# Two transformer layers with lag attention, softmax attention and routed experts

A Trainium2 kernel in raw Bass, and a series of changes to it. Each change is traced through the code, then its result is given.

The kernel runs two layers over 16 batches of 256 tokens, with `g.x` kept in SBUF between phases. `spectra`, `lags` and `mix` form layer 0's attention from spectra and a softmax over lags. In `mix`, a `Routing` object also normalises each batch, picks two experts per token and scatters the rows to `g.routed`, which `experts` then reads tile by tile. Each engine runs its own loop, mostly through `skewed`, which keeps several batches in flight at different stages. Counting semaphores such as `spec_ready`, `rank_done` and `seen_ready`, raised once per batch, order the engines, together with two-slot buffers such as `xr[p]` and `spec[p]`.

## The inputs

The reference program's inputs, by name, type and shape:

~~~text
x: float32 [16, 256, 256]
ctx_1024: float32 [16, 256, 256]
g_xattn: float32 [2]
g_ffn: float32 [2]
L0_xattn_Wq: float32 [256, 256]
L0_xattn_bq: float32 [256]
L0_xattn_Wk: float32 [256, 256]
L0_xattn_bk: float32 [256]
L0_xattn_Wv: float32 [256, 256]
L0_xattn_bv: float32 [256]
L0_xattn_Wo: float32 [256, 256]
L0_xattn_bo: float32 [256]
L0_ffn_Wg: float32 [8, 256]
L0_ffn_W1: float32 [8, 512, 256]
L0_ffn_b1: float32 [8, 512]
L0_ffn_W2: float32 [8, 512, 256]
L0_ffn_b2: float32 [8, 512]
L0_ffn_W3: float32 [8, 256, 512]
L0_ffn_b3: float32 [8, 256]
L1_xattn_Wq: float32 [256, 256]
L1_xattn_Wk: float32 [256, 256]
L1_xattn_Wv: float32 [256, 256]
L1_xattn_Wo: float32 [256, 256]
L1_ffn_router_w: float32 [256, 8]
L1_ffn_router_b: float32 [8]
L1_ffn_sw1: float32 [256, 512]
L1_ffn_sb1: float32 [512]
L1_ffn_sw2: float32 [512, 256]
L1_ffn_sb2: float32 [256]
L1_ffn_ew1: float32 [8, 256, 512]
L1_ffn_eb1: float32 [8, 512]
L1_ffn_ew2: float32 [8, 512, 256]
L1_ffn_eb2: float32 [8, 256]
~~~

## The kernel

This version passes the check below. Parts that the changes do not touch are left out, as marked.

~~~python
from contextlib import ExitStack
import numpy as np
import concourse.bass as bass
from concourse import mybir
P = 128
B, S, D = 16, 256, 256
H, C = 16, 16
KD = D // P
TOK = B * S
NTT = TOK // P
E, F = 8, 512
KF = F // P
TOPK, LAGS = 2, 5
NT = 2 * TOK // P + E
REGION = TOK + P
EPS = 1e-5
GROUP = P // H
HALF = TOK // P // 2
LOWEST, TAKEN = -3.0e38, -3.2e38
f32 = mybir.dt.float32
bf16 = mybir.dt.bfloat16
i32 = mybir.dt.int32
u32 = mybir.dt.uint32
ALU = mybir.AluOpType
ACT = mybir.ActivationFunctionType
AX = mybir.AxisListType.X
ds = bass.ds
class Memory:
# ... lines 29 to 34 left out
    def sb(self, name, shape, dt=f32):
        return self.stack.enter_context(self.nc.sbuf_tensor("sb_" + name, shape, dt))
    def bank(self, name, shape=(P, 512), dt=f32):
        return self.stack.enter_context(self.nc.psum_tensor(name, list(shape), dt))
    def sem(self, name):
        return self.stack.enter_context(self.nc.semaphore(name))
# ... lines 41 to 56 left out
def active(step, stage, count=B):
    return not isinstance(step, int) or 0 <= step - stage < count
def skewed(engine, depth, body, count=B):
    first = depth + depth % 2
    for step in range(first):
        body(step, step % 2)
    with engine.Fori(first // 2, count // 2) as j:
        for p in range(2):
            body(j * 2 + p, p)
    for step in range(count, count + depth):
        body(step, step % 2)
def filled(n, parity, inc):
    return n * (inc // 2) + inc - parity * (inc // 2)
def bc(ap, axis, n):
    shape = list(ap.shape)
    shape[axis] = n
    return ap.broadcast_to(shape)
# ... lines 74 to 79 left out
def spectra(nc, io, g):
    with Memory(nc) as m:
# ... lines 82 to 113 left out
        def _(sp):
            sp.dma_start(g.dft[:], rows(io["dft"])).then_inc(consts_in, 16)
            sp.dma_start(wq[:], rows(io["L0_xattn_Wq"])).then_inc(consts_in, 16)
            sp.dma_start(wkv[:, :, 0:D], rows(io["L0_xattn_Wk"])).then_inc(consts_in, 16)
            sp.dma_start(wkv[:, :, D:2 * D], rows(io["L0_xattn_Wv"])).then_inc(consts_in, 16)
            sp.wait_ge(zeroed, 1)
            for n, name in enumerate(("L0_xattn_bq", "L0_xattn_bk", "L0_xattn_bv")):
                sp.dma_start(bias0[0:1, n * D:(n + 1) * D],
                             io[name].rearrange("(a n) -> a n", a=1)).then_inc(consts_in, 16)
            with sp.Fori(0, B // 2) as j:
                for p in range(2):
                    b = j * 2 + p
                    sp.wait_ge(cf_done, b + 1)
                    sp.dma_start(ctx_in[p][:], io["ctx"][:, ds(b * KD, KD), :]).then_inc(in_loaded[p], 16)
                    sp.dma_start(g.x[:, ds(b * KD, KD), :], io["x"][:, ds(b * KD, KD), :])\
                        .then_inc(in_loaded[p], 16)
            sp.dma_start(g.icorr[:], rows(io["icorr"])).then_inc(g.later_in, 16)
            sp.dma_start(g.iout[:], rows(io["iout"])).then_inc(g.later_in, 16)
            sp.dma_start(g.wo0[:], rows(io["L0_xattn_Wo"])).then_inc(g.later_in, 16)
            sp.dma_start(g.router0[:], rows(io["L0_ffn_Wg"])).then_inc(g.later_in, 16)
            sp.dma_start(g.bo[:], over_partitions(io["L0_xattn_bo"], D)).then_inc(g.later_in, 16)
            sp.dma_start(g.gates[:, 0:2], over_partitions(io["g_xattn"], 2)).then_inc(g.later_in, 16)
            sp.dma_start(g.gates[:, 2:4], over_partitions(io["g_ffn"], 2)).then_inc(g.later_in, 16)
            for e in range(E - 1):
                load_expert0(sp, io, g, e)
        @block.gpsimd
        def _(pool):
# ... lines 141 to 175 left out
            def scale_of_rows(b, p):
                pool.wait_ge(moments_ready, b + 1)
                nc.gpsimd.tensor_tensor(rstd[:, p, :], moments[:, p, :, 1], bc(g.eps[:], 1, KD), ALU.add)
                pool.drain()
                nc.gpsimd.tensor_tensor(rstd[:, p, :], rstd[:, p, :], bc(g.neg_half[:], 1, KD), ALU.pow)\
                    .then_inc(rstd_ready, 1)
            pool.drain()
            with pool.Fori(0, B // 2) as j:
# ... lines 184 to 213 left out
        def _(dve):
            dve.sem_inc(spec_used, 1)
            def normalise(b, p):
                dve.wait_ge(in_loaded[p], b * 16 + (32 - 16 * p))
                for t in range(KD):
                    nc.vector.bn_stats(stats[:, t, :], g.x[:, ds(b * KD + t, 1), :])
                dve.drain()
                for t in range(KD):
                    k = nc.vector.bn_aggr(moments[:, p, t, :], stats[:, t, :])
                k.then_inc(moments_ready, 1)
                dve.drain()
                dve.wait_ge(rstd_ready, b + 1)
                dve.wait_ge(xf_done, b + 1)
                for t in range(KD):
                    k = nc.vector.tensor_scalar(xn[p][:, t, :], g.x[:, ds(b * KD + t, 1), :],
                                                moments[:, p, t, 0:1], rstd[:, p, t:t + 1],
                                                ALU.subtract, ALU.mult)
                k.then_inc(xn_ready, 1)
            def cross_spectrum(b, p):
                dve.wait_ge(q_done, b + 1)
                nc.vector.tensor_tensor(qs[:, 0, :], q_ps[0][:, 0:D], bias0[:, 0:D], ALU.add)
                dve.wait_ge(kv_done, b * 2 + 1)
                nc.vector.tensor_tensor(ks[:, 0, :], kv_ps[0][:, 0:D], bias0[:, D:2 * D], ALU.add)
                nc.vector.tensor_tensor(g.v_spec[:, ds(b, 1), 0, :], kv_ps[0][:, D:2 * D],
                                        bias0[:, 2 * D:3 * D], ALU.add).then_inc(dve_copied, 1)
                dve.drain()
                dve.wait_ge(act_copied, b + 1)
                nc.vector.tensor_tensor(prod[:, 0:2, :], qs[:], ks[:], ALU.mult)
                nc.vector.tensor_tensor(prod[:, 2, :], qs[:, 0, :], ks[:, 1, :], ALU.mult)
                nc.vector.tensor_tensor(prod[:, 3, :], qs[:, 1, :], ks[:, 0, :], ALU.mult)\
                    .then_inc(spec_used, 1)
                dve.drain()
                nc.vector.tensor_reduce(summed[:], prod[:].rearrange("p a (h c) -> p a h c", c=C), AX, ALU.add)
                dve.drain()
                nc.vector.scalar_tensor_tensor(g.cross[:, 0, ds(b * H, H)], summed[:, 1, :], g.not_dc[:],
                                               summed[:, 0, :], ALU.mult, ALU.add)
                nc.vector.tensor_tensor(edge[:, 0, :], summed[:, 2, :], summed[:, 3, :], ALU.subtract)
                nc.vector.tensor_scalar(edge[:, 1, :], summed[:, 1, :], g.only_dc[:], None, ALU.mult)
                dve.drain()
                nc.vector.scalar_tensor_tensor(g.cross[:, 1, ds(b * H, H)], edge[:, 0, :], g.not_dc[:],
                                               edge[:, 1, :], ALU.mult, ALU.add)
            normalise(0, 0)
            normalise(1, 1)
            dve.wait_ge(bias_ready, 1)
            dve.wait_ge(g.consts_made, 2)
            nc.vector.tensor_reduce(g.parity[:], g.parity_rows[:], AX, ALU.add)
            with dve.Fori(0, B // 2 - 1) as j:
                for p in range(2):
                    b = j * 2 + p
                    normalise(b + 2, p)
                    cross_spectrum(b, p)
            cross_spectrum(B - 2, 0)
            cross_spectrum(B - 1, 1)
        @block.tensor
        def _(pe):
            pe.sem_inc(xf_done, 2)
            pe.sem_inc(cf_done, 2)
            def forward(b, p):
                pe.wait_ge(xn_ready, b + 1)
                pe.wait_ge(xf_copied, b + 1)
                for c in range(KD):
                    for t in range(KD):
                        k = nc.tensor.matmul(xf_ps[:, c * S:(c + 1) * S], xn[p][:, t, c * P:(c + 1) * P],
                                             g.dft[:, t, :], start=t == 0, stop=t == KD - 1)
# ... lines 278 to 310 left out
def lags(nc, io, g):
    G2 = B // GROUP
    with Memory(nc) as m:
# ... lines 314 to 329 left out
        def _(sp):
            load_expert0(sp, io, g, E - 1)
        @block.tensor
        def _(pe):
            pe.wait_ge(g.later_in, 16 * 7)
            for i in range(G2):
                for f in range(2):
                    k = nc.tensor.matmul(corr_ps[i][:, 0:S], g.cross[:, f, i * P:(i + 1) * P],
                                         g.icorr[:, f, :], start=f == 0, stop=f == 1)
                k.then_inc(corr_done, 1)
            for i in range(G2):
                pe.wait_ge(weight_ready, i + 1)
                for t in range(KD):
                    k = nc.tensor.transpose(wt_ps[:, t * G2 * P + i * P:t * G2 * P + (i + 1) * P],
                                            weight[:, i, t * P:(t + 1) * P], g.ident[:])
            k.then_inc(wt_done, 1)
            pe.wait_ge(wt_copied, 1)
            for f in range(2):
                for t in range(KD):
                    k = nc.tensor.matmul(ws_ps[:, f * B * H:(f + 1) * B * H], g.dft[:, t, f * P:(f + 1) * P],
                                         weight_t[:, t, :], start=t == 0, stop=t == KD - 1)
            k.then_inc(ws_done, 1)
        @block.scalar
        def _(act):
            act.wait_ge(g.later_in, 16 * 7)
            nc.scalar.activation(g.gates[:], g.gates[:], ACT.Tanh).then_inc(g.gates_ready, 1)
            for i in range(G2):
                act.wait_ge(exp_in, i + 1)
                nc.scalar.activation(expd[:, i, :], corr[:, i, 0:S], ACT.Exp, bias=neg_max[:, i:i + 1])\
                    .then_inc(exp_done, 1)
            act.wait_ge(wt_done, 1)
            nc.scalar.copy(flat(weight_t), wt_ps[:]).then_inc(wt_copied, 1)
        @block.vector
        def _(dve):
# ... lines 364 to 389 left out
            nc.vector.tensor_copy(g.w_same[:, 0, :], ws_ps[:, 0:B * H])
            nc.vector.tensor_scalar(g.w_other[:, 1, :], ws_ps[:, B * H:2 * B * H], g.not_dc[:], None, ALU.mult)
            nc.vector.tensor_scalar(g.w_other[:, 0, :], ws_ps[:, B * H:2 * B * H], g.not_dc[:], -1.0,
                                    ALU.mult, ALU.mult)
            nc.vector.tensor_scalar(g.w_same[:, 1, :], ws_ps[:, B * H:2 * B * H], g.only_dc[:], None, ALU.mult)
            dve.drain()
            nc.vector.scalar_tensor_tensor(g.w_same[:, 1, :], g.w_same[:, 0, :], g.not_dc[:],
                                           g.w_same[:, 1, :], ALU.mult, ALU.add)
class Routing:
    def __init__(self, m, g, layer, xr_ps, small_ps):
        self.g, self.layer, self.xr_ps, self.small_ps = g, layer, xr_ps, small_ps
        n = f"r{layer}_"
        self.stats = m.sb(n + "stats", [P, KD, 6])
        self.moments = m.sb(n + "moments", [P, KD, 2])
        self.rstd = m.sb(n + "rstd", [P, KD])
        self.xr = [m.sb(n + f"xr{p}", [P, KD, D]) for p in range(2)]
        self.xrt = m.sb(n + "xrt", [P, KD, S])
# ... lines 407 to 415 left out
        self.pos_i = [m.sb(n + f"pos_i{p}", [P, KD * TOPK], i32) for p in range(2)]
        (self.moments_ready, self.rstd_ready, self.xr_ready, self.xrt_done, self.xrt_copied,
         self.logits_done, self.mask_ready, self.rank_done, self.pos_ready, self.seen_ready) = (
            m.sem(n + s) for s in ("moments_ready", "rstd_ready", "xr_ready", "xrt_done", "xrt_copied",
                                   "logits_done", "mask_ready", "rank_done", "pos_ready", "seen_ready"))
        self.scattered = [m.sem(n + f"scattered{p}") for p in range(2)]
        self.per_batch = 16 * (KD * TOPK + (1 if layer else 0))
    def vector_norm(self, nc, dve, b):
        for t in range(KD):
            nc.vector.bn_stats(self.stats[:, t, :], self.g.x[:, ds(b * KD + t, 1), :])
        dve.drain()
        for t in range(KD):
            k = nc.vector.bn_aggr(self.moments[:, t, :], self.stats[:, t, :])
        k.then_inc(self.moments_ready, 1)
    def vector_rows(self, nc, dve, b, p):
        dve.wait_ge(self.rstd_ready, b + 1)
        if not self.layer:
            nc.vector.reciprocal(self.rstd[:], self.rstd[:])
            dve.drain()
        if not isinstance(b, int) or b >= 2:
            dve.wait_ge(self.scattered[p], filled(b - 2, p, self.per_batch))
        for t in range(KD):
            k = nc.vector.tensor_scalar(self.xr[p][:, t, :], self.g.x[:, ds(b * KD + t, 1), :],
                                        self.moments[:, t, 0:1], self.rstd[:, t:t + 1],
                                        ALU.subtract, ALU.mult)
        k.then_inc(self.xr_ready, 1)
    def vector_pick(self, nc, dve, b):
        g = self.g
        dve.wait_ge(self.logits_done, b + 1)
        logits_ps = self.small_ps[:, 0:KD * E].rearrange("p (t e) -> p t e", e=E)
        if self.layer:
            nc.vector.tensor_tensor(self.logits[:], logits_ps, bc(g.router_b[:], 1, KD), ALU.add)
        else:
            nc.vector.tensor_copy(self.logits[:], logits_ps)
# ... lines 450 to 460 left out
        nc.vector.tensor_tensor(self.onehot[:].rearrange("p t k e -> p (t k) e"),
                                bc(g.expert_of[:].rearrange("p (a e) -> p a e", a=1), 1, KD * TOPK),
                                bc(self.top_f[:].rearrange("p t (k c) -> p (t k) c", c=1), 2, E), ALU.is_equal)
        dve.drain()
        nc.vector.tensor_tensor(self.mask[:], self.onehot[:, :, 0, :], self.onehot[:, :, 1, :], ALU.add)\
            .then_inc(self.mask_ready, 1)
    def vector_place(self, nc, dve, b, p):
        g = self.g
        dve.wait_ge(self.rank_done, b + 1)
        rank_ps = self.small_ps[:, 32:32 + KD * E].rearrange("p (t e) -> p t e", e=E)
        nc.vector.tensor_tensor(self.rank[:], rank_ps, bc(g.region_of[:].rearrange("p (a e) -> p a e", a=1), 1, KD),
                                ALU.add)
        nc.vector.tensor_tensor(g.seen[:], g.seen[:], self.mask[:, 0, :], ALU.add)
        dve.drain()
        nc.vector.tensor_tensor(g.seen[:], g.seen[:], self.mask[:, 1, :], ALU.add).then_inc(self.seen_ready, 1)
        for t in range(KD):
            nc.vector.tensor_tensor(self.pos_f[:, t, :, :], self.onehot[:, t, :, :],
                                    bc(self.rank[:, t:t + 1, :], 1, TOPK), ALU.mult)
        dve.drain()
        pos = g.pos[:, ds(b * KD, KD), :]
        nc.vector.tensor_reduce(pos, self.pos_f[:], AX, ALU.add)
        dve.drain()
        nc.vector.tensor_copy(self.pos_i[p][:].rearrange("p (t k) -> p t k", k=TOPK), pos)\
            .then_inc(self.pos_ready, 1)
    def gpsimd_rstd(self, nc, pool, b):
        pool.wait_ge(self.moments_ready, b + 1)
        nc.gpsimd.tensor_tensor(self.rstd[:], self.moments[:, :, 1], bc(self.g.eps[:], 1, KD), ALU.add)
        pool.drain()
        nc.gpsimd.tensor_tensor(self.rstd[:], self.rstd[:], bc(self.g.neg_half[:], 1, KD), ALU.pow)\
            .then_inc(self.rstd_ready, 1)
    def scalar_deviation(self, nc, act, b):
        act.wait_ge(self.moments_ready, b + 1)
        nc.scalar.activation(self.rstd[:], self.moments[:, :, 1], ACT.Sqrt, bias=self.g.eps[:])\
            .then_inc(self.rstd_ready, 1)
    def gpsimd_scatter(self, nc, pool, b, p):
        pool.wait_ge(self.pos_ready, b + 1)
        nc.gpsimd.tensor_tensor(self.to[p][:], self.pos_i[p][:], self.g.zero_i[:], ALU.add)
        pool.drain()
        for t in range(KD):
            for k in range(TOPK):
                at = t * TOPK + k
                pool.indirect_dma_start(
                    self.g.routed, bass.IndirectOffsetOnAxis(ap=self.to[p][:, at:at + 1], axis=0),
                    self.xr[p][:, t, :], None).then_inc(self.scattered[p], 16)
        if self.layer:
            pool.dma_start(
                self.g.routed[ds(b * S + E * REGION, S), :].rearrange("(t p) d -> p t d", p=P),
                self.xr[p][:]).then_inc(self.scattered[p], 16)
    def scalar(self, nc, act, b):
        act.wait_ge(self.xrt_done, b + 1)
        nc.scalar.copy(flat(self.xrt), self.xr_ps[:]).then_inc(self.xrt_copied, 1)
    def tensor_turn(self, nc, pe, b, p):
        g = self.g
        pe.wait_ge(self.xr_ready, b + 1)
        for t in range(KD):
            for c in range(KD):
                k = nc.tensor.transpose(self.xr_ps[:, c * S + t * P:c * S + (t + 1) * P],
                                        self.xr[p][:, t, c * P:(c + 1) * P], g.ident[:])
        k.then_inc(self.xrt_done, 1)
    def tensor_logits(self, nc, pe, b):
        g = self.g
        pe.wait_ge(self.xrt_copied, b + 1)
        pe.wait_ge(self.seen_ready, b + 1)
        router = g.router1 if self.layer else g.router0
        for t in range(KD):
            for c in range(KD):
                k = nc.tensor.matmul(self.small_ps[:, t * E:(t + 1) * E], self.xrt[:, c, t * P:(t + 1) * P],
                                     router[:, c, :], start=c == 0, stop=c == KD - 1)
        k.then_inc(self.logits_done, 1)
    def tensor_rank(self, nc, pe, b):
        g = self.g
        pe.wait_ge(self.mask_ready, b + 1)
        pe.wait_ge(self.seen_ready, b + 1)
        for t in range(KD):
            out = self.small_ps[:, 32 + t * E:32 + (t + 1) * E]
            nc.tensor.matmul(out, g.before[:], self.mask[:, t, :], start=True, stop=False)
            if t:
                nc.tensor.matmul(out, g.ones[:], self.mask[:, 0, :], start=False, stop=False)
            k = nc.tensor.matmul(out, g.ones[:], g.seen[:], start=False, stop=True)
        k.then_inc(self.rank_done, 1)
def mix(nc, io, g):
    with Memory(nc) as m:
        same = m.sb("same", [P, 2, D])
        other = m.sb("other", [P, 2, D])
        spec = [m.sb(f"out_spec{p}", [P, 2, D]) for p in range(2)]
        ot = m.sb("ot", [P, KD, S])
        one_row = m.sb("one_row", [1, P])
        ot_ps, y_ps, xr_ps, small_ps = m.bank("ot_ps"), m.bank("y_ps"), m.bank("xr_ps"), m.bank("small_ps")
        r = Routing(m, g, 0, xr_ps, small_ps)
        other_ready = m.sem("c_other_ready")
        spec_ready, ot_done, ot_copied = m.sem("c_spec_ready"), m.sem("c_ot_done"), m.sem("c_ot_copied")
        y_done, x_done, ones_ready = m.sem("c_y_done"), m.sem("c_x_done"), m.sem("c_ones_ready")
        block = m.stack.enter_context(nc.Block())
        def heads(ap):
            return ap.rearrange("p a (h c) -> p a h c", c=C)
        def per_head(w, b, a):
            return bc(w[:, a, ds(b * H, H)].rearrange("p (h c) -> p h c", c=1), 2, C)
        @block.gpsimd
        def _(pool):
            nc.gpsimd.memset(one_row[:], 1.0).then_inc(ones_ready, 1)
            def body(s, p):
                if active(s, 0):
                    pool.wait_ge(spec_ready, s + 1)
                    for a in range(2):
                        k = nc.gpsimd.tensor_tensor(
                            other[:, a, :].rearrange("p (h c) -> p h c", c=C),
                            g.v_spec[:, ds(s, 1), 1 - a, :].rearrange("p a (h c) -> p (a h) c", c=C),
                            per_head(g.w_other, s, a), ALU.mult)
                    k.then_inc(other_ready, 1)
                if active(s, 3):
                    r.gpsimd_scatter(nc, pool, s - 3, 1 - p)
            skewed(pool, 3, body)
            for p in range(2):
                pool.wait_ge(r.scattered[p], r.per_batch * (B // 2))
        @block.scalar
        def _(act):
            def body(s, p):
                if active(s, 1):
                    act.wait_ge(ot_done, s)
                    nc.scalar.copy(flat(ot), ot_ps[:]).then_inc(ot_copied, 1)
                if active(s, 2):
                    r.scalar(nc, act, s - 2)
                if active(s, 1):
                    r.scalar_deviation(nc, act, s - 1)
            act.preload_act_table(ACT.Sqrt)
            skewed(act, 3, body)
        @block.vector
        def _(dve):
            dve.sem_inc(spec_ready, 1)
            nc.vector.memset(g.seen[:], 0.0).then_inc(r.seen_ready, 1)
            def body(s, p):
                dve.drain()
                if active(s, 0):
                    for a in range(2):
                        nc.vector.tensor_tensor(
                            same[:, a, :].rearrange("p (h c) -> p h c", c=C),
                            g.v_spec[:, ds(s, 1), a, :].rearrange("p a (h c) -> p (a h) c", c=C),
                            per_head(g.w_same, s, a), ALU.mult)
                    dve.drain()
                if active(s, 3):
                    r.vector_place(nc, dve, s - 3, 1 - p)
                if active(s, 0):
                    dve.wait_ge(other_ready, s + 1)
                    nc.vector.tensor_tensor(spec[p][:], same[:], other[:], ALU.add).then_inc(spec_ready, 1)
                if active(s, 1):
                    b = s - 1
                    dve.wait_ge(y_done, b + 1)
                    xb = g.x[:, ds(b * KD, KD), :]
                    nc.vector.scalar_tensor_tensor(xb, y_ps[:].rearrange("p (t d) -> p t d", d=D),
                                                   g.gates[:, 0:1], xb, ALU.mult, ALU.add).then_inc(x_done, 1)
                    dve.drain()
                    r.vector_norm(nc, dve, b)
                if active(s, 2):
                    r.vector_pick(nc, dve, s - 2)
                if active(s, 1):
                    r.vector_rows(nc, dve, s - 1, 1 - p)
            skewed(dve, 3, body)
        @block.tensor
        def _(pe):
            pe.wait_ge(ones_ready, 1)
            def body(s, p):
                b = s - 1
                if active(s, 1):
                    pe.wait_ge(spec_ready, b + 2)
                    for c in range(KD):
                        for f in range(2):
                            k = nc.tensor.matmul(ot_ps[:, c * S:(c + 1) * S], spec[1 - p][:, f, c * P:(c + 1) * P],
                                                 g.iout[:, f, :], start=f == 0, stop=f == 1)
                    k.then_inc(ot_done, 1)
                if active(s, 3):
                    r.tensor_rank(nc, pe, s - 3)
                if active(s, 2):
                    r.tensor_turn(nc, pe, s - 2, p)
                if active(s, 1):
                    pe.wait_ge(ot_copied, b + 1)
                    wait_past_zero(pe, x_done, b)
                    for t in range(KD):
                        out = y_ps[:, t * D:(t + 1) * D]
                        nc.tensor.matmul(out, one_row[:], g.bo[0:1, :], start=True, stop=False)
                        for c in range(KD):
                            k = nc.tensor.matmul(out, ot[:, c, t * P:(t + 1) * P], g.wo0[:, c, :],
                                                 start=False, stop=c == KD - 1)
                    k.then_inc(y_done, 1)
                if active(s, 2):
                    r.tensor_logits(nc, pe, s - 2)
            skewed(pe, 3, body)
def plan(nc, io, g, layer):
    with Memory(nc) as m:
        n = f"p{layer}_"
        count = m.sb(n + "count", [P, E])
        tiles_i = m.sb(n + "tiles_i", [P, E], i32)
        tiles = m.sb(n + "tiles", [P, E])
        ends = m.sb(n + "ends", [P, E])
        shift = m.sb(n + "shift", [P, E])
        one = m.sb(n + "one", [P, E])
        over = m.sb(n + "over", [P, NT, E])
        work = m.sb(n + "work", [P, NT, E])
        plan_f = m.sb(n + "plan_f", [P, 4, NT])
# ... lines 659 to 667 left out
        def _(pe):
            nc.tensor.matmul(count_ps[:, 0:E], g.ones[:], g.seen[:], start=True, stop=True).then_inc(counted, 1)
        @block.gpsimd
        def _(pool):
            if layer:
                nc.gpsimd.memset(g.plan[:, 0, NT:NT + NTT], E)
                nc.gpsimd.iota(g.plan[:, 1, NT:NT + NTT], pattern=[[P, NTT]], base=E * REGION,
                               channel_multiplier=0)
        @block.scalar
        def _(act):
            act.wait_ge(diff_ready, 1)
            nc.scalar.activation(expd[:], expd[:], ACT.Exp).then_inc(exp_done, 1)
        @block.sync
        def _(sp):
            sp.wait_ge(counts_ready, 1)
            for e in range(E):
                c = sp.value_load(count_i[0:1, e:e + 1], min_val=0, max_val=TOK)
                sp.dma_start(g.routed[ds(c + e * REGION, P), :], g.zeros[:]).then_inc(done, 16)
            sp.wait_ge(done, 16 * E)
        @block.vector
        def _(dve):
# ... lines 689 to 734 left out
            dve.wait_ge(exp_done, 1)
            v.tensor_scalar(packed[:, 0:NTT], expd[:], 1.0, None, ALU.add)
            dve.drain()
            v.reciprocal(packed[:, 0:NTT], packed[:, 0:NTT])
            dve.drain()
            v.tensor_scalar(g.share[:, 0, :], packed[:, 0:NTT], g.gates[:, 2 + layer:3 + layer], None, ALU.mult)
            dve.drain()
            v.tensor_tensor(g.share[:, 1, :], g.share[:, 0, :], expd[:], ALU.mult)
def experts(nc, io, g, layer):
    tiles = NT + (NTT if layer else 0)
    ups = 1 if layer else 2
    slots = E + layer
    width = (ups * KD * F) + KF * D
    w = g.ffn_flat[:, 0:slots * width].rearrange("p (e n) -> p e n", n=width)
    up_bias = g.v_flat[:, 0:slots * ups * F].rearrange("p (e n) -> p e n", n=ups * F)
    with Memory(nc) as m:
        n = f"e{layer}_"
        xg = [m.sb(n + f"xg{p}", [P, D]) for p in range(2)]
        xt = [m.sb(n + f"xt{p}", [P, KD, P]) for p in range(2)]
# ... lines 754 to 764 left out
        xg_loaded = [m.sem(n + f"xg_loaded{p}") for p in range(2)]
        stored = [m.sem(n + f"stored{p}") for p in range(2)]
        xt_done, xt_copied, up_done, pre_ready, act_done, h_ready, ht_done, ht_copied, out_done, out_ready = (
            m.sem(n + s) for s in ("xt_done", "xt_copied", "up_done", "pre_ready", "act_done", "h_ready",
                                   "ht_done", "ht_copied", "out_done", "out_ready"))
        block = m.stack.enter_context(nc.Block())
        @block.sync
        def _(sp):
            def body(s, p):
                if active(s, 0, tiles):
                    row = sp.value_load(g.plan[0:1, 1, ds(s, 1)], min_val=0, max_val=(E + 1) * REGION - P)
                    if not isinstance(s, int) or s >= 2:
                        sp.wait_ge(xt_done, s - 1)
                    sp.dma_start(xg[p][:], g.routed[ds(row, P), :]).then_inc(xg_loaded[p], 16)
            skewed(sp, 3, body, tiles)
        @block.gpsimd
        def _(pool):
            def body(s, p):
                if active(s, 3, tiles):
                    pool.wait_ge(out_ready, s - 2)
                    pool.dma_start(g.expert_out[layer][ds((s - 3) * P, P), :], out[1 - p][:])\
                        .then_inc(stored[1 - p], 16)
            skewed(pool, 3, body, tiles)
            for p in range(2):
                pool.wait_ge(stored[p], 16 * (tiles // 2))
        @block.scalar
        def _(act):
            for e in range(slots):
                if e == E:
                    names = ("L1_ffn_sb1", "L1_ffn_sb2")
                else:
                    names = ("L1_ffn_eb1", "L1_ffn_eb2") if layer else ("L0_ffn_b1", "L0_ffn_b2", "L0_ffn_b3")
                for u, name in enumerate(names):
                    dst = down_bias[:, e, :] if u == ups else up_bias[:, e, u * F:(u + 1) * F]
                    act.dma_start(dst, over_partitions(io[name] if e == E else io[name][e], D if u == ups else F))\
                        .then_inc(bias_in, 16)
            act.preload_act_table(ACT.Gelu if layer else ACT.Silu)
            def body(s, p):
                if active(s, 2, tiles):
                    i = s - 2
                    act.wait_ge(ht_done, i + 1)
                    if not isinstance(i, int) or i >= 2:
                        act.wait_ge(out_done, i - 1)
                    nc.scalar.copy(flat(ht[p]), ht_ps[:]).then_inc(ht_copied, 1)
                if active(s, 0, tiles):
                    act.wait_ge(xt_done, s + 1)
                    nc.scalar.copy(flat(xt[p]), xt_ps[:, 0:D]).then_inc(xt_copied, 1)
                if active(s, 1, tiles):
                    i = s - 1
                    act.wait_ge(pre_ready, i + 1)
                    wait_past_zero(act, ht_done if layer else h_ready, i)
                    dst, func = (h, ACT.Gelu) if layer else (act_out, ACT.Silu)
                    nc.scalar.activation(dst[:], pre[:], func).then_inc(act_done, 1)
            skewed(act, 3, body, tiles)
        @block.vector
        def _(dve):
            dve.wait_ge(bias_in, 16 * slots * (ups + 1))
            def body(s, p):
                if active(s, 1, tiles):
                    i = s - 1
                    e = dve.value_load(g.plan[0:1, 0, ds(i, 1)], min_val=0, max_val=slots - 1)
                    dve.wait_ge(up_done, i * ups + 1)
                    wait_past_zero(dve, act_done, i)
                    nc.vector.tensor_tensor(pre[:], up_ps[0][1 - p][:], up_bias[:, ds(e, 1), 0:F], ALU.add)\
                        .then_inc(pre_ready, 1)
                    if not layer:
                        dve.drain()
                        dve.wait_ge(up_done, i * ups + 2)
                        nc.vector.tensor_tensor(lin[:], up_ps[1][1 - p][:], up_bias[:, ds(e, 1), F:2 * F], ALU.add)
                        dve.drain()
                        dve.wait_ge(act_done, i + 1)
                        wait_past_zero(dve, ht_done, i)
                        nc.vector.tensor_tensor(h[:], act_out[:], lin[:], ALU.mult).then_inc(h_ready, 1)
                if active(s, 3, tiles):
                    i = s - 3
                    e = dve.value_load(g.plan[0:1, 0, ds(i, 1)], min_val=0, max_val=slots - 1)
                    dve.wait_ge(out_done, i + 1)
                    if not isinstance(i, int) or i >= 2:
                        dve.wait_ge(stored[1 - p], filled(i - 2, 1 - p, 16))
                    nc.vector.tensor_tensor(out[1 - p][:], out_ps[:, 0:D], down_bias[:, ds(e, 1), :], ALU.add)\
                        .then_inc(out_ready, 1)
            skewed(dve, 3, body, tiles)
        @block.tensor
        def _(pe):
            pe.wait_ge(g.ffn_in if not layer else g.ffn1_in, 16 * (E * 3 if not layer else 2 * slots))
            def body(s, p):
                if active(s, 1, tiles):
# ... lines 852 to 860 left out
                if active(s, 2, tiles):
                    i = s - 2
                    pe.wait_ge(act_done if layer else h_ready, i + 1)
                    wait_past_zero(pe, ht_copied, i)
                    for f in range(KF):
# ... lines 866 to 874 left out
                if active(s, 3, tiles):
                    i = s - 3
                    e = pe.value_load(g.plan[0:1, 0, ds(i, 1)], min_val=0, max_val=slots - 1)
                    pe.wait_ge(ht_copied, i + 1)
                    wait_past_zero(pe, out_ready, i)
                    for f in range(KF):
                        at = ups * KD * F + f * D
# ... lines 882 to 885 left out
def attention(nc, io, g, tail, room):
    QUAD = 4
    NQ = H // QUAD
    CV = 32
    bank_of = [h % 3 for h in range(H - 1)] + [1]
    RING = 2 * QUAD
    fr = mybir.dt.float32r
    with Memory(nc) as m:
# ... lines 894 to 943 left out
        def _(sp):
            def body(s, p):
                if active(s, 0):
                    if not isinstance(s, int) or s >= 2:
                        sp.wait_ge(made["ctx_t"], s - 1)
                    sp.dma_start(ctx_in[p], io["ctx"][:, ds(s * KD, KD), :]).then_inc(ctx_loaded[p], 16)
            skewed(sp, 3, body)
        @block.gpsimd
        def _(pool):
# ... lines 953 to 955 left out
            def body(s, p):
                if active(s, 1):
                    pool.wait_ge(moments_ready, s)
                    nc.gpsimd.tensor_tensor(rstd[:], moments[:, :, 1], bc(g.eps[:], 1, KD), ALU.add)
                    pool.drain()
                    nc.gpsimd.tensor_tensor(rstd[:], rstd[:], bc(g.neg_half[:], 1, KD), ALU.pow)\
                        .then_inc(rstd_ready, 1)
                if active(s, 0):
                    pool.wait_ge(rows_used, s + 1)
                    nc.gpsimd.tensor_copy(idx[p][:], g.packed_i[:, ds(s * (KD * TOPK), KD * TOPK)])
                    pool.drain()
                    for at in range(KD * TOPK):
                        pool.indirect_dma_start(
                            eo[p][:, at, :], None, g.expert_out[0],
                            bass.IndirectOffsetOnAxis(ap=idx[p][:, at:at + 1], axis=0)).then_inc(gathered[p], 16)
                if active(s, 3):
                    r.gpsimd_rstd(nc, pool, s - 3)
                    r.gpsimd_scatter(nc, pool, s - 3, 1 - p)
# ... lines 974 to 977 left out
        def _(act):
            act.preload_act_table(ACT.Exp)
            def leave(name, n, dst, bank, scale=None):
                act.wait_ge(made[name], n + 1)
                dst = dst.rearrange("p a b -> p (a b)")
# ... lines 983 to 1022 left out
        def _(dve):
            dve.sem_inc(rows_used, 2)
            nc.vector.memset(g.seen[:], 0.0).then_inc(r.seen_ready, 1)
            def scale_values(n, par, quad):
                q = quad % 2
# ... lines 1028 to 1038 left out
            def combine(n, par):
# ... lines 1040 to 1052 left out
                for t in range(KD):
                    k = nc.vector.bn_aggr(moments[:, t, :], stats[:, t, :])
                k.then_inc(moments_ready, 1)
            def body(s, p):
                a, b, c = s - 1, s - 2, s - 3
                on1, on2, on3 = active(s, 1), active(s, 2), active(s, 3)
                for h in range(H):
                    if on2:
                        dve.wait_ge(scores_done, b * H + h + 1)
                        nc.vector.tensor_reduce(neg_max[:, h % RING, :],
                                                s_ps[bank_of[h]][:].rearrange("p (t n) -> p t n", n=S),
                                                AX, ALU.max, negate=True).then_inc(max_ready, 1)
                    if h == 0 and on3:
                        scale_values(c, 1 - p, NQ - 1)
# ... lines 1067 to 1082 left out
                    if h == 6 and on1:
                        dve.wait_ge(rstd_ready, a + 1)
                        for t in range(KD):
                            k = nc.vector.tensor_scalar(xn[:, t, :], g.x[:, ds(a * KD + t, 1), :],
# ... lines 1087 to 1205 left out
def finish(nc, io, g):
    with Memory(nc) as m:
# ... lines 1208 to 1216 left out
        def _(pool):
            with pool.Fori(0, B // 2) as j:
                for p in range(2):
                    b = j * 2 + p
                    pool.wait_ge(rows_used, b + 1)
                    nc.gpsimd.tensor_copy(idx[p][:], g.packed_i[:, ds(b * KD * TOPK, KD * TOPK)])
                    pool.drain()
                    for at in range(KD * TOPK):
                        pool.indirect_dma_start(
                            eo[p][:, at, :], None, g.expert_out[1],
                            bass.IndirectOffsetOnAxis(ap=idx[p][:, at:at + 1], axis=0)).then_inc(gathered[p], 16)
        @block.sync
        def _(sp):
            with sp.Fori(0, B // 2) as j:
                for p in range(2):
                    b = j * 2 + p
                    sp.wait_ge(rows_used, b + 1)
                    sp.dma_start(shared[p][:], g.expert_out[1][ds(b * S + NT * P, S), :]
                                 .rearrange("(t p) d -> p t d", p=P)).then_inc(shared_in[p], 16)
        @block.scalar
        def _(act):
            with act.Fori(0, B) as b:
                act.wait_ge(ready, b + 1)
                act.dma_start(io["out"][:, ds(b * KD, KD), :], g.x[:, ds(b * KD, KD), :]).then_inc(stored, 16)
            act.wait_ge(stored, 16 * B)
        @block.vector
        def _(dve):
            dve.sem_inc(rows_used, 2)
            with dve.Fori(0, B // 2) as j:
                for p in range(2):
                    b = j * 2 + p
                    dve.wait_ge(shared_in[p], (j + 1) * 16)
                    xb = g.x[:, ds(b * KD, KD), :]
                    nc.vector.scalar_tensor_tensor(xb, shared[p][:], g.gates[:, 3:4], xb, ALU.mult, ALU.add)
                    dve.drain()
                    dve.wait_ge(gathered[p], (j + 1) * (16 * KD * TOPK))
                    for k in range(TOPK):
                        for t in range(KD):
                            xb = g.x[:, ds(b * KD + t, 1), :]
                            last = nc.vector.scalar_tensor_tensor(
                                xb, eo[p][:, t * TOPK + k, :], g.share[:, k, ds(b * KD + t, 1)], xb,
                                ALU.mult, ALU.add)
                        dve.drain()
                    dve.sem_inc(rows_used, 1)
                    dve.sem_inc(ready, 1)
def build(nc, io, upto=99):
    with Memory(nc) as g:
        g.routed = nc.dram_tensor("routed_rows", [(E + 1) * REGION, D], f32, kind="Internal").ap()
        g.expert_out = [nc.dram_tensor(f"expert_rows{n}", [(NT + n * NTT) * P, D], f32, kind="Internal").ap()
# ... lines 1266 to 1316 left out
        def _(sp):
            for dst, name in ((g.wq1, "L1_xattn_Wq"), (g.wk1, "L1_xattn_Wk"), (g.wv1, "L1_xattn_Wv"),
                              (g.wo1, "L1_xattn_Wo")):
                sp.dma_start(dst[:], rows(io[name])).then_inc(g.attn1_in, 16)
            sp.dma_start(g.router1[:], rows(io["L1_ffn_router_w"])).then_inc(g.attn1_in, 16)
            sp.dma_start(g.router_b[:, 0, :], over_partitions(io["L1_ffn_router_b"], E)).then_inc(g.attn1_in, 16)
            for e in range(E + 1):
                up = io["L1_ffn_ew1"][e] if e < E else io["L1_ffn_sw1"]
                down = io["L1_ffn_ew2"][e] if e < E else io["L1_ffn_sw2"]
                sp.dma_start(w[:, e, 0:KD * F].rearrange("p (k n) -> p k n", k=KD), rows(up)).then_inc(g.ffn1_in, 16)
                sp.dma_start(w[:, e, KD * F:].rearrange("p (k n) -> p k n", k=KF), rows(down)).then_inc(g.ffn1_in, 16)
TRANSPOSED = ("L0_xattn_Wq", "L0_xattn_Wk", "L0_xattn_Wv", "L0_xattn_Wo", "L0_ffn_Wg", "L0_ffn_W1", "L0_ffn_W2",
# ... lines 1329 to 1343 left out
def kernel(**inputs):
# ... lines 1345 to 1352 left out
    io = {n: nc.dram_tensor(n, a.shape, mybir.dt.from_np(a.dtype), kind="ExternalInput").ap()
          for n, a in arrays.items()}
    out = nc.dram_tensor("out", (B, S, D), f32, kind="ExternalOutput").ap()
# ... lines 1356 to 1363 left out
~~~

## The check

Each version is built for the chip and then run in the instruction-level simulator with its race detector on. The run must end, and the outputs must be finite and agree with the reference within bounds. A version can fail by a data race (a PSUM bank conflict among them), a semaphore race, a deadlock, NaN or inf, wrong values, a read of memory that it has not written, or a refusal by the build. The simulator fills memory that was never written with NaN and refuses most reads of bytes that still belong to an earlier tile.

## Change 1, to the kernel above

~~~diff
--- before.py
+++ after.py
@@ -429,9 +429,6 @@
         k.then_inc(self.moments_ready, 1)
     def vector_rows(self, nc, dve, b, p):
         dve.wait_ge(self.rstd_ready, b + 1)
-        if not self.layer:
-            nc.vector.reciprocal(self.rstd[:], self.rstd[:])
-            dve.drain()
         if not isinstance(b, int) or b >= 2:
             dve.wait_ge(self.scattered[p], filled(b - 2, p, self.per_batch))
         for t in range(KD):
@@ -487,10 +484,6 @@
         nc.gpsimd.tensor_tensor(self.rstd[:], self.moments[:, :, 1], bc(self.g.eps[:], 1, KD), ALU.add)
         pool.drain()
         nc.gpsimd.tensor_tensor(self.rstd[:], self.rstd[:], bc(self.g.neg_half[:], 1, KD), ALU.pow)\
-            .then_inc(self.rstd_ready, 1)
-    def scalar_deviation(self, nc, act, b):
-        act.wait_ge(self.moments_ready, b + 1)
-        nc.scalar.activation(self.rstd[:], self.moments[:, :, 1], ACT.Sqrt, bias=self.g.eps[:])\
             .then_inc(self.rstd_ready, 1)
     def gpsimd_scatter(self, nc, pool, b, p):
         pool.wait_ge(self.pos_ready, b + 1)
@@ -569,6 +562,8 @@
                     k.then_inc(other_ready, 1)
                 if active(s, 3):
                     r.gpsimd_scatter(nc, pool, s - 3, 1 - p)
+                if active(s, 1):
+                    r.gpsimd_rstd(nc, pool, s - 1)
             skewed(pool, 3, body)
             for p in range(2):
                 pool.wait_ge(r.scattered[p], r.per_batch * (B // 2))
@@ -580,9 +575,6 @@
                     nc.scalar.copy(flat(ot), ot_ps[:]).then_inc(ot_copied, 1)
                 if active(s, 2):
                     r.scalar(nc, act, s - 2)
-                if active(s, 1):
-                    r.scalar_deviation(nc, act, s - 1)
-            act.preload_act_table(ACT.Sqrt)
             skewed(act, 3, body)
         @block.vector
         def _(dve):
@@ -620,6 +612,8 @@
             pe.wait_ge(ones_ready, 1)
             def body(s, p):
                 b = s - 1
+                if active(s, 3):
+                    r.tensor_rank(nc, pe, s - 3)
                 if active(s, 1):
                     pe.wait_ge(spec_ready, b + 2)
                     for c in range(KD):
@@ -627,8 +621,6 @@
                             k = nc.tensor.matmul(ot_ps[:, c * S:(c + 1) * S], spec[1 - p][:, f, c * P:(c + 1) * P],
                                                  g.iout[:, f, :], start=f == 0, stop=f == 1)
                     k.then_inc(ot_done, 1)
-                if active(s, 3):
-                    r.tensor_rank(nc, pe, s - 3)
                 if active(s, 2):
                     r.tensor_turn(nc, pe, s - 2, p)
                 if active(s, 1):
~~~

Layer 0's `rstd` now comes from `gpsimd_rstd` on GpSimd instead of a ScalarE `Sqrt` plus a VectorE `reciprocal`, and `tensor_rank` moves to the front of the TensorE body in `mix`. Two things are to be checked: whether the waits on `other_ready`, `pos_ready`, `moments_ready` and `rstd_ready` form no cycle, and whether `tensor_rank` and `tensor_logits` write `small_ps` only after VectorE's earlier reads.

GpSimd's step `s` waits `spec_ready` at `s + 1`, given in VectorE's step `s - 1`, then `pos_ready` at `s - 2`, then `moments_ready` at `s`. VectorE's step `s` runs `vector_place` for `s - 3`, waits `other_ready`, which needs only GpSimd's first section, then runs `vector_norm`, and waits `rstd_ready` and then `scattered[p]` last, in `vector_rows`; the scatter of `s - 3`, which raises that `scattered[p]`, stands before `gpsimd_rstd` in GpSimd's step `s`. So each GpSimd wait is fed before VectorE waits for what follows it. `tensor_rank` for `s - 3` needs `mask_ready` and `seen_ready` at `s - 2`, both from VectorE's step `s - 1`. No circle closes.

`seen_ready` has one count from the `memset` and one per `vector_place`, raised behind a `dve.drain()` that follows the read of `rank_ps`. `tensor_rank` for batch `b` waits `b + 1`, so the ranks of `b - 1` are read; its wait on `mask_ready` stands behind `vector_pick`'s read of the logits of `b`. `tensor_logits` for `s - 2` waits `seen_ready` at `s - 1`, the `vector_place` of `s - 3`. Every write of `small_ps` follows the reads before it.

Verdict: it passes the check.

Result: the version passed the check.

## Change 2, on top of change 1

~~~diff
--- before.py
+++ after.py
@@ -513,7 +513,6 @@
     def tensor_logits(self, nc, pe, b):
         g = self.g
         pe.wait_ge(self.xrt_copied, b + 1)
-        pe.wait_ge(self.seen_ready, b + 1)
         router = g.router1 if self.layer else g.router0
         for t in range(KD):
             for c in range(KD):
@@ -537,12 +536,13 @@
         other = m.sb("other", [P, 2, D])
         spec = [m.sb(f"out_spec{p}", [P, 2, D]) for p in range(2)]
         ot = m.sb("ot", [P, KD, S])
-        one_row = m.sb("one_row", [1, P])
+        x_bo = m.sb("x_bo", [P, KD, D])
+        gbo = m.sb("gbo", [P, 1, D])
         ot_ps, y_ps, xr_ps, small_ps = m.bank("ot_ps"), m.bank("y_ps"), m.bank("xr_ps"), m.bank("small_ps")
         r = Routing(m, g, 0, xr_ps, small_ps)
         other_ready = m.sem("c_other_ready")
         spec_ready, ot_done, ot_copied = m.sem("c_spec_ready"), m.sem("c_ot_done"), m.sem("c_ot_copied")
-        y_done, x_done, ones_ready = m.sem("c_y_done"), m.sem("c_x_done"), m.sem("c_ones_ready")
+        y_done, x_done, xbo_ready = m.sem("c_y_done"), m.sem("c_x_done"), m.sem("c_xbo_ready")
         block = m.stack.enter_context(nc.Block())
         def heads(ap):
             return ap.rearrange("p a (h c) -> p a h c", c=C)
@@ -550,7 +550,9 @@
             return bc(w[:, a, ds(b * H, H)].rearrange("p (h c) -> p h c", c=1), 2, C)
         @block.gpsimd
         def _(pool):
-            nc.gpsimd.memset(one_row[:], 1.0).then_inc(ones_ready, 1)
+            pool.wait_ge(g.gates_ready, 1)
+            nc.gpsimd.tensor_scalar(gbo[:, 0, :], g.bo[:], g.gates[:, 0:1], None, ALU.mult)
+            pool.drain()
             def body(s, p):
                 if active(s, 0):
                     pool.wait_ge(spec_ready, s + 1)
@@ -560,11 +562,15 @@
                             g.v_spec[:, ds(s, 1), 1 - a, :].rearrange("p a (h c) -> p (a h) c", c=C),
                             per_head(g.w_other, s, a), ALU.mult)
                     k.then_inc(other_ready, 1)
-                if active(s, 3):
-                    r.gpsimd_scatter(nc, pool, s - 3, 1 - p)
                 if active(s, 1):
                     r.gpsimd_rstd(nc, pool, s - 1)
-            skewed(pool, 3, body)
+                if active(s, 0):
+                    pool.wait_ge(x_done, s + 1)
+                    nc.gpsimd.tensor_tensor(x_bo[:], g.x[:, ds(s * KD, KD), :], bc(gbo[:], 1, KD), ALU.add)\
+                        .then_inc(xbo_ready, 1)
+                if active(s, 2):
+                    r.gpsimd_scatter(nc, pool, s - 2, p)
+            skewed(pool, 2, body)
             for p in range(2):
                 pool.wait_ge(r.scattered[p], r.per_batch * (B // 2))
         @block.scalar
@@ -575,45 +581,43 @@
                     nc.scalar.copy(flat(ot), ot_ps[:]).then_inc(ot_copied, 1)
                 if active(s, 2):
                     r.scalar(nc, act, s - 2)
-            skewed(act, 3, body)
+            skewed(act, 2, body)
         @block.vector
         def _(dve):
             dve.sem_inc(spec_ready, 1)
+            dve.sem_inc(x_done, 1)
             nc.vector.memset(g.seen[:], 0.0).then_inc(r.seen_ready, 1)
             def body(s, p):
-                dve.drain()
                 if active(s, 0):
+                    dve.drain()
                     for a in range(2):
                         nc.vector.tensor_tensor(
                             same[:, a, :].rearrange("p (h c) -> p h c", c=C),
                             g.v_spec[:, ds(s, 1), a, :].rearrange("p a (h c) -> p (a h) c", c=C),
                             per_head(g.w_same, s, a), ALU.mult)
                     dve.drain()
-                if active(s, 3):
-                    r.vector_place(nc, dve, s - 3, 1 - p)
-                if active(s, 0):
                     dve.wait_ge(other_ready, s + 1)
                     nc.vector.tensor_tensor(spec[p][:], same[:], other[:], ALU.add).then_inc(spec_ready, 1)
+                if active(s, 2):
+                    r.vector_pick(nc, dve, s - 2)
                 if active(s, 1):
                     b = s - 1
                     dve.wait_ge(y_done, b + 1)
-                    xb = g.x[:, ds(b * KD, KD), :]
-                    nc.vector.scalar_tensor_tensor(xb, y_ps[:].rearrange("p (t d) -> p t d", d=D),
-                                                   g.gates[:, 0:1], xb, ALU.mult, ALU.add).then_inc(x_done, 1)
+                    dve.wait_ge(xbo_ready, b + 1)
+                    nc.vector.scalar_tensor_tensor(
+                        g.x[:, ds(b * KD, KD), :], y_ps[:].rearrange("p (t d) -> p t d", d=D),
+                        g.gates[:, 0:1], x_bo[:], ALU.mult, ALU.add).then_inc(x_done, 1)
                     dve.drain()
                     r.vector_norm(nc, dve, b)
                 if active(s, 2):
-                    r.vector_pick(nc, dve, s - 2)
+                    r.vector_place(nc, dve, s - 2, p)
                 if active(s, 1):
                     r.vector_rows(nc, dve, s - 1, 1 - p)
-            skewed(dve, 3, body)
+            skewed(dve, 2, body)
         @block.tensor
         def _(pe):
-            pe.wait_ge(ones_ready, 1)
             def body(s, p):
                 b = s - 1
-                if active(s, 3):
-                    r.tensor_rank(nc, pe, s - 3)
                 if active(s, 1):
                     pe.wait_ge(spec_ready, b + 2)
                     for c in range(KD):
@@ -625,17 +629,15 @@
                     r.tensor_turn(nc, pe, s - 2, p)
                 if active(s, 1):
                     pe.wait_ge(ot_copied, b + 1)
-                    wait_past_zero(pe, x_done, b)
                     for t in range(KD):
-                        out = y_ps[:, t * D:(t + 1) * D]
-                        nc.tensor.matmul(out, one_row[:], g.bo[0:1, :], start=True, stop=False)
                         for c in range(KD):
-                            k = nc.tensor.matmul(out, ot[:, c, t * P:(t + 1) * P], g.wo0[:, c, :],
-                                                 start=False, stop=c == KD - 1)
+                            k = nc.tensor.matmul(y_ps[:, t * D:(t + 1) * D], ot[:, c, t * P:(t + 1) * P],
+                                                 g.wo0[:, c, :], start=c == 0, stop=c == KD - 1)
                     k.then_inc(y_done, 1)
                 if active(s, 2):
                     r.tensor_logits(nc, pe, s - 2)
-            skewed(pe, 3, body)
+                    r.tensor_rank(nc, pe, s - 2)
+            skewed(pe, 2, body)
 def plan(nc, io, g, layer):
     with Memory(nc) as m:
         n = f"p{layer}_"
~~~

`mix` is shortened to a skew of two, the output bias is folded into `x_bo` on GpSimd, and waits on `x_done` before `y_ps` and on `seen_ready` in `tensor_logits` are removed. Two things are to be checked: whether VectorE has finished reading `y_ps` before the next batch's matmuls overwrite it, and whether `tensor_logits` writes `small_ps` only after `vector_place` has read the previous ranks.

TensorE writes `y_ps` for batch `s - 1` in step `s`, and VectorE reads it in its own step `s`, with a `dve.drain()` behind the read. TensorE's next write is in step `s + 1`, behind `tensor_turn` for `s - 1`, which waits `xr_ready` at `s`. `vector_rows` gives that count at the end of VectorE's step `s`, so the read is over. The sum is unchanged: y times gate, plus x plus gate times bias. GpSimd rewrites `x_bo` for batch `s` behind `x_done` at `s + 1`, which VectorE's read of `x_bo` for batch `s - 1` raises.

In `mix`, `tensor_logits` for `s - 2` follows `tensor_turn` for `s - 2`, whose `xr_ready` at `s - 1` ends VectorE's step `s - 1`; `vector_place` for `s - 3` stands earlier in that step. In `attention`, GpSimd issues `gpsimd_rstd` for batch `b` one step after `gpsimd_scatter` for `b - 1`, which waits `pos_ready` at `b`, the end of `vector_place`. `vector_rows` waits for that `rstd_ready`, and `xr_ready`, `xrt_done` and `xrt_copied` carry the order to `tensor_logits`. In both layers the previous ranks are read first.

Verdict: it passes the check.

Result: the version passed the check.

## Change 3, on top of change 2

~~~diff
--- before.py
+++ after.py
@@ -260,8 +260,9 @@
             with dve.Fori(0, B // 2 - 1) as j:
                 for p in range(2):
                     b = j * 2 + p
-                    normalise(b + 2, p)
+                    normalise(b + 1, 1 - p)
                     cross_spectrum(b, p)
+            normalise(B - 1, 1)
             cross_spectrum(B - 2, 0)
             cross_spectrum(B - 1, 1)
         @block.tensor
~~~

In `spectra`, the VectorE loop calls `normalise(b + 1, 1 - p)` in place of `normalise(b + 2, p)`, `normalise(B - 1, 1)` follows the loop, and both leading calls stay. Two things are to be checked: whether `moments_ready` and `xn_ready` reach `b + 1` only once batch `b` is in `moments` and `xn[p]`, and whether VectorE writes `xn[p]` only after TensorE's last read.

VectorE runs `normalise(0, 0)` and `normalise(1, 1)`, then the loop. At `j = 0`, `p = 0` it has `b = 0`, so `normalise(b + 1, 1 - p)` is `normalise(1, 1)` a second time. Each call adds one to `moments_ready` and `xn_ready`: they stand at 3 with only batches 0 and 1 done, and end at 2 + 14 + 1 = 17 for 16 batches.

The second call waits `in_loaded[1]` at 32 and `rstd_ready` at 2, which the first call already saw, and `xf_done` at 2, which `pe.sem_inc(xf_done, 2)` gives before any `forward`. It then writes `xn[1]`. `forward` for batch 1 waits `xn_ready` at 2, reached by the first call, and its matmuls read `xn[1]`. Nothing orders that read against the second write: a data race on `xn[1]`.

The rewritten values are equal, but the shifted count does harm on a chip: `scale_of_rows` for batch 2 passes `moments_ready` at 3 before batch 2's moments exist. That concerns the loop's second body; the racing write is in the first.

Verdict: it fails with a data race.

Result: the version failed with a data race.

~~~text
RaceCondition: Single-core race (core 0)
READ(sb_xn1) without proper synchronization with prior op WRITE(sb_xn1) which is DVE instruction #18, but this READ is only synchronized with DVE instructions through #12.
Prior Instruction I-340 : DVE TensorScalarPtr wait:S[a_xf_done]>=R[DVE_tmp_336] out=[dt.float32@sb_xn1_set:[[512, 128], [1, 256]]] in=[dt.float32@sb_x_set:R[DVE_tmp_321][[8192, 128], [1, 256]], dt.float32@sb_ln0_moments_set+4:[[8, 128], [1, 1]], dt.float32@sb_ln0_rstd_set+2:[[4, 128], [1, 1]]] op0=AluOpType.subtract reverse0=False op1=AluOpType.mult reverse1=False apply_transpose=False is_tensor_scalar_addr=False is_scalar_tensor_tensor=False is_tensor_tensor_scan=False negate_second_output=False 
[cut]
~~~

## Change 4, on top of change 1

~~~diff
--- before.py
+++ after.py
@@ -485,6 +485,10 @@
         pool.drain()
         nc.gpsimd.tensor_tensor(self.rstd[:], self.rstd[:], bc(self.g.neg_half[:], 1, KD), ALU.pow)\
             .then_inc(self.rstd_ready, 1)
+    def scalar_deviation(self, nc, act, b):
+        act.wait_ge(self.moments_ready, b + 1)
+        nc.scalar.activation(self.rstd[:], self.moments[:, :, 1], ACT.Sqrt, bias=self.g.eps[:])\
+            .then_inc(self.rstd_ready, 1)
     def gpsimd_scatter(self, nc, pool, b, p):
         pool.wait_ge(self.pos_ready, b + 1)
         nc.gpsimd.tensor_tensor(self.to[p][:], self.pos_i[p][:], self.g.zero_i[:], ALU.add)
@@ -612,8 +616,6 @@
             pe.wait_ge(ones_ready, 1)
             def body(s, p):
                 b = s - 1
-                if active(s, 3):
-                    r.tensor_rank(nc, pe, s - 3)
                 if active(s, 1):
                     pe.wait_ge(spec_ready, b + 2)
                     for c in range(KD):
@@ -621,6 +623,8 @@
                             k = nc.tensor.matmul(ot_ps[:, c * S:(c + 1) * S], spec[1 - p][:, f, c * P:(c + 1) * P],
                                                  g.iout[:, f, :], start=f == 0, stop=f == 1)
                     k.then_inc(ot_done, 1)
+                if active(s, 3):
+                    r.tensor_rank(nc, pe, s - 3)
                 if active(s, 2):
                     r.tensor_turn(nc, pe, s - 2, p)
                 if active(s, 1):
~~~

In `mix`, `tensor_rank` moves from the front of the TensorE body to just after the `ot_ps` matmuls, and a method `scalar_deviation` is added to `Routing`. Two things are to be checked: whether `rank_done` still arrives for `vector_place` without a cycle through `spec_ready` and `ot_done`, and whether `gpsimd_rstd` remains the only writer of `rstd` and the only source of `rstd_ready`.

TensorE's step `s` begins with the wait on `spec_ready` at `s + 1`. `sem_inc` gives one and each batch one more, so the count comes with batch `s - 1` in VectorE's step `s - 1`. `ot_done` then reaches `s` with no need of this step's ranks. `tensor_rank` for `s - 3` waits `mask_ready` at `s - 2`, from `vector_pick` for `s - 3`, and `seen_ready` at `s - 2`, from the `memset` and `vector_place` up to `s - 4`; both lie in VectorE's step `s - 1`. VectorE's step `s` waits `rank_done` at `s - 2` before it makes the next `spec`, which TensorE needs only in step `s + 1`. No cycle forms.

`gpsimd_rstd` writes `rstd` for batch `b` behind `moments_ready` at `b + 1` and adds one to `rstd_ready`. VectorE raises `moments_ready` for `b + 1` only after `vector_rows` has used `rstd` for `b`. `scalar_deviation` would write the same buffer, but the diff adds a definition and no call, and the version it starts from has no method of that name to call. `gpsimd_rstd` stays the only producer.

Verdict: it passes the check.

Result: the version passed the check.

## Change 5, on top of change 2

~~~diff
--- before.py
+++ after.py
@@ -485,6 +485,10 @@
         pool.drain()
         nc.gpsimd.tensor_tensor(self.rstd[:], self.rstd[:], bc(self.g.neg_half[:], 1, KD), ALU.pow)\
             .then_inc(self.rstd_ready, 1)
+    def scalar_deviation(self, nc, act, b):
+        act.wait_ge(self.moments_ready, b + 1)
+        nc.scalar.activation(self.rstd[:], self.moments[:, :, 1], ACT.Sqrt, bias=self.g.eps[:])\
+            .then_inc(self.rstd_ready, 1)
     def gpsimd_scatter(self, nc, pool, b, p):
         pool.wait_ge(self.pos_ready, b + 1)
         nc.gpsimd.tensor_tensor(self.to[p][:], self.pos_i[p][:], self.g.zero_i[:], ALU.add)
@@ -513,6 +517,7 @@
     def tensor_logits(self, nc, pe, b):
         g = self.g
         pe.wait_ge(self.xrt_copied, b + 1)
+        pe.wait_ge(self.seen_ready, b + 1)
         router = g.router1 if self.layer else g.router0
         for t in range(KD):
             for c in range(KD):
~~~

`tensor_logits` gains a wait for `seen_ready` to reach `b + 1`, and a method `scalar_deviation` is added to `Routing` without a call in the printed code. Two things are to be checked: whether `seen_ready` can reach that count in both layers before anything that depends on `logits_done` for the same batch, and whether `rstd` and `rstd_ready` keep `gpsimd_rstd` as their only producer.

`seen_ready` holds one from the `memset` of `g.seen` and one per `vector_place`, so `b + 1` means batch `b - 1` is placed. In `mix`, `tensor_logits` for `s - 2` already stands behind `tensor_turn`, whose `xr_ready` at `s - 1` comes from `vector_rows` in VectorE's step `s - 1`, after `vector_place` for `s - 3`. In `attention`, `xrt_copied` at `b + 1` needs `xr_ready`, and that needs `rstd_ready` at `b + 1`. GpSimd's `gpsimd_rstd` for `b` follows `gpsimd_scatter` for `b - 1`, which waits `pos_ready` at `b`; `vector_place` raises `seen_ready` before `pos_ready`. In both layers the count is there when the `xrt_copied` wait above passes, and no logits of batch `b` are needed for it.

`gpsimd_rstd` writes `rstd` and adds one to `rstd_ready` per batch. `scalar_deviation` names the same buffer and semaphore, but the diff holds no call, and the version it starts from has no method of that name, so none of its lines calls one. The single producer remains.

Verdict: it passes the check.

Result: the version passed the check.
